# A change to a kernel

A Trainium2 kernel in raw Bass. Each change is traced through the code before it is run; then its result is given, and at the end why.

## The inputs

From the reference program:

~~~python
kernel_name = 'mk_metaformer_d2_conv_nchw256_r4_7bec02'
~~~

The reference program's inputs, by name, type and shape:

~~~text
x: float32 [16, 64, 16, 16]
L0_conv_w_qkv: float32 [768, 64]
L0_conv_w_out: float32 [64, 256]
L0_conv_b_out: float32 [64]
L0_ffn_W_gat: float32 [64, 16]
L0_ffn_att_src: float32 [4, 4]
L0_ffn_att_dst: float32 [4, 4]
L0_ffn_b_gat: float32 [16]
L0_ffn_ln_gamma: float32 [16]
L0_ffn_ln_beta: float32 [16]
L0_ffn_W1: float32 [4, 64, 128]
L0_ffn_b1: float32 [4, 128]
L0_ffn_W2: float32 [4, 128, 64]
L0_ffn_b2: float32 [4, 64]
L0_ffn_edge_index: int32 [2, 262144]
L1_conv_W_qkv: float32 [384, 64]
L1_conv_W_out: float32 [64, 128]
L1_conv_b_out: float32 [64]
L1_conv_g_norm: float32 [64]
L1_conv_g_out: float32 [64]
L1_ffn_Wg: float32 [64, 8]
L1_ffn_bg: float32 [8]
L1_ffn_W1: float32 [8, 64, 256]
L1_ffn_b1: float32 [8, 256]
L1_ffn_W2: float32 [8, 256, 64]
L1_ffn_b2: float32 [8, 64]
~~~

## The kernel

This version passes the check below. Parts that the changes do not touch are left out, as marked.

~~~python
from contextlib import ExitStack
import concourse.bass as bass
from concourse import mybir
F32 = mybir.dt.float32
BF16 = mybir.dt.bfloat16
I32 = mybir.dt.int32
ALU = mybir.AluOpType
ACT = mybir.ActivationFunctionType
X = mybir.AxisListType.X
RMAX = bass.bass_isa.ReduceOp.max
P = 128
B, C, HW = 16, 64, 256
NODES = B * HW
NT = NODES // P
QT = 8
NQ = NT // QT
QB = 4
HEADS, NE0 = 4, 4
F0 = HEADS * NE0
HID0 = 128
NE1, HID1 = 8, 256
NH1 = HID1 // P
RING = 8
# ... lines 24 to 32 left out
ITERS = GC // ITC
# ... lines 34 to 39 left out
G0 = NODES // XT0 // ITERS
OT = XT0 // P
LO = NODES // P
FV = F0 + HEADS
FS = HEADS + F0
FD = 2 * HEADS
FH = FV // 2
HEAD_DIM = 32
LN_C_EPS, LN_T_EPS, LN_EPS, RMS_EPS = 1e-6, 1e-5, 1e-5, 1e-12
SLOPE = 0.2
def metaformer(nc, ins, table_s, table_d, out):
    (x, w_qkv0, w_out0, b_out0, W_gat, att_src, att_dst, b_gat, ln_gamma, ln_beta, W1_0, b1_0, W2_0, b2_0,
     edges, w_qkv1, w_out1, b_out1, g_norm, g_out, Wg, bg, W1_1, b1_1, W2_1, b2_1) = ins
    with ExitStack() as ctx:
        def sb(name, shape, dt=F32):
            return ctx.enter_context(nc.sbuf_tensor(name, shape, dt))
        sems = {}
        def sem(name):
            if name not in sems:
                sems[name] = ctx.enter_context(nc.semaphore(name))
            return sems[name]
        PS = ctx.enter_context(nc.psum_tensor("PS", [P, 8, 512], F32))
        ident = sb("ident", [P, P])
        ident_b = sb("ident_b", [P, P], BF16)
        zeros = sb("zeros", [P, FH * LO])
        ones = sb("ones", [3, P], BF16)
        b2row = sb("b2row", [3, NE0 * C])
        b2bias = sb("b2bias", [3, NE0 * C], BF16)
        iota_i = sb("iota_i", [P, P], I32)
# ... lines 69 to 75 stand in the diff
        wqkv1 = sb("wqkv1", [P, 3, C])
        wo0 = sb("wo0", [C, 256])
        wo1 = sb("wo1", [C, P])
        b1r0 = sb("b1r0", [NE0, P])
        b1r1 = sb("b1r1", [NE1 * NH1, P])
        wkvT0 = sb("wkvT0", [C, 512])
        wqkvT1 = sb("wqkvT1", [C, 384])
        cols = sb("cols", [P, 3 * C + NE0 + NE1 * NH1])
        woT0 = cols[:, 0:2 * C].rearrange("p (g c) -> p g c", g=2)
        woT1 = cols[:, 2 * C:3 * C].rearrange("p (g c) -> p g c", g=1)
        b1c0 = cols[:, 3 * C:3 * C + NE0]
        b1c1 = cols[:, 3 * C + NE0:]
# ... lines 88 to 91 left out
        w2_0 = sb("w2_0", [HID0, NE0, C])
        b2x3 = sb("b2x3", [3 * NE1, C])
        b2s = sb("b2s", [3 * NE1, 3, C], BF16)
        pick = sb("pick", [3 * NE1, NE1, P], BF16)
# ... lines 96 to 99 left out
        gparts = sb("gparts", [P, NT, 3, NE1], BF16)
# ... lines 101 to 103 left out
        bo1 = sb("bo1", [P, C])
# ... lines 105 to 107 left out
        xt = sb("xt", [P, NT, C])
        xn = sb("xn", [P, NT, C])
        sq = sb("sq", [P, NT, C])
        num = sb("num", [P, 2, NT, FV])
        red = sb("red", [P, 8, NT])
# ... lines 113 to 118 left out
        big = sb("big", [P, 12800])
# ... lines 120 to 139 left out
        gT = wide[0:3 * NE1, 6144:8192].bitcast(BF16)
# ... lines 141 to 163 left out
        last = sb("last", [P, FS])
# ... lines 165 to 170 left out
        nod = sb("nod", [P, 6, NT, HEADS])
        cnt = sb("cnt", [P, NT])
        sc = sb("sc", [P, 4, NT, NE1])
        hid0 = xn[:, 0:XT0 * NE0 // C, :].rearrange("p t c -> p (t c)").rearrange("p (e n) -> p e n", e=NE0)
        block = ctx.enter_context(nc.Block())
# ... lines 176 to 182 stand in the diff
            a = ap.unsqueeze(axis)
            shape = list(a.shape)
            shape[axis] = n
            return a.broadcast_to(shape)
        def nth(it, a):
            return it * NB + (a + 1)
        def row(v, n=P):
            return v.unsqueeze(0).broadcast_to([n, v.shape[0]])
        @block.sync
        def _(sp):
# ... lines 193 to 204 left out
            ):
                sp.dma_start(dst, src).then_inc(sem("conv_weights_in"), 16)
# ... lines 207 to 217 left out
            ):
                sp.dma_start(dst, src).then_inc(sem("ffn0_weights_in"), 16)
# ... lines 220 to 226 left out
            ):
                sp.dma_start(dst, src).then_inc(sem("layer1_weights_in"), 16)
# ... lines 229 to 234 left out
            sp.dma_start(last[:, :], table_s[NODES - 1:NODES, :].broadcast_to([P, FS])).then_inc(sem("last_in"), 16)
            sp.wait_ge(sem("sums_read"), 1)
            for h in range(2):
                sp.dma_start(w1_1[C * h:C * (h + 1), :].rearrange("p (e n) -> p e n", e=NE1),
# ... lines 239 to 244 left out
                             ob[0:C, 512 * q:512 * (q + 1)].rearrange("c (b n) -> c b n", b=2)).then_inc(sem("y_out"), 16)
            sp.wait_ge(sem("y_out"), 128)
# ... lines 247 to 264 stand in the diff
                                        base=-NE1 * k, pattern=[[-1, NE1], [0, P]], channel_multiplier=1)\
                    .then_inc(sem("pick_steps"), 1)
            def split_weights():
# ... lines 268 to 272 left out
                def split(src, n, parts, r0, r1):
                    split_step(nc.gpsimd.tensor_copy(parts[0], src))
                    split_step(nc.gpsimd.tensor_tensor(r0, src, parts[0], ALU.subtract))
                    split_step(nc.gpsimd.tensor_copy(parts[1], r0))
                    split_step(nc.gpsimd.tensor_tensor(r1, r0, parts[1], ALU.subtract))
                    split_step(nc.gpsimd.tensor_copy(parts[2], r1))
                pool.wait_ge(sem("layer1_weights_in"), 144)
                n3 = 3 * NE1
                split(b2x3[:, :], C, [b2s[:, k, :] for k in range(3)], rsc[0:n3, 0, 0:C], rsc[0:n3, 1, 0:C])
                split(wg[:, :], NE1, [wg_s[:, k, :] for k in range(3)], rsc[:, 0, 0:NE1], rsc[:, 1, 0:NE1])
                split_step(nc.gpsimd.tensor_copy(wg_s[C:P, 2, :], wg_s[C:P, 0, :]))
                pool.wait_ge(sem("experts1_in"), 48)
                for k in range(4):
                    cs = slice(512 * k, 512 * (k + 1))
# ... lines 287 to 303 stand in the diff
            nc.gpsimd.partition_all_reduce(gmax[:, 1, :], gmax[:, 0, :], P, RMAX).then_inc(sem("score_all"), 1)
            def gathers(it, t):
# ... lines 306 to 325 left out
            with nc.gpsimd.If(left > 0):
                with nc.gpsimd.Fori(0, REST) as g:
                    pool.wait_ge(sem("decoded"), g + 2)
                    nc.gpsimd.sem_inc(sem("staging_seen"), 1)
                    with nc.gpsimd.Fori(0, ITERS) as t:
# ... lines 331 to 349 stand in the diff
            nc.scalar.copy(cols[:, 0:3 * C], PS[:, 6, 0:3 * C]).then_inc(sem("weights_made"), 1)
            nc.scalar.copy(cols[:, 3 * C:], PS[:, 6, 3 * C:3 * C + NE0 + NE1 * NH1]).then_inc(sem("weights_made"), 1)
            def channel_major(stage, scale=None):
                for k in range(8):
                    act.wait_ge(sem(f"{stage}_turned"), k + 1)
                    src = PS[0:C, 6 + k % 2, :]
                    dst = xc[:, 512 * k:512 * (k + 1)]
                    if scale is None:
                        ins = nc.scalar.copy(dst, src)
                    else:
                        ins = nc.scalar.activation(dst, src, ACT.Copy, scale=scale)
                    ins.then_inc(sem(f"{stage}_xc"), 1)
            def pixel_softmax(L, G, yscale=1.0):
                N = NQ * G
                for u in range(N + 1):
                    if u < N:
# ... lines 366 to 369 left out
                        for b in range(QB):
                            bank = 2 * (u % 2) + b // 2
                            nc.scalar.activation(ek[:, u % 2, HW * b:HW * (b + 1)],
                                                 PS[:, bank, HW * (b % 2):HW * (b % 2 + 1)],
                                                 ACT.Exp, bias=nmx[:, u, b:b + 1],
                                                 accum_out=ksum[:, g, QB * q + b:QB * q + b + 1])\
                                .then_inc(sem(f"{L}_kexp"), 1)
                    if u >= 1:
# ... lines 378 to 382 left out
                        nc.scalar.copy(ekt[:, v % 2, 4:8, :], PS[:, 5, :].rearrange("p (t n) -> p t n", n=P))\
                            .then_inc(sem(f"{L}_ekt_a"), 1)
                        act.wait_ge(sem(f"{L}_ymade"), v + 1)
                        nc.scalar.activation(Ys[L == "c1"][:, g, QB * q:QB * (q + 1), :],
                                             PS[0:C, 6, :].rearrange("p (b n) -> p b n", n=P), ACT.Copy, scale=yscale)\
                            .then_inc(sem(f"{L}_yv"), 1)
            channel_major("ln0")
            pixel_softmax("c0", 2)
            for h in range(2):
# ... lines 392 to 404 stand in the diff
                for a in range(NB):
                    edge_exps(t, a)
# ... lines 407 to 419 stand in the diff
                with nc.scalar.Fori(0, REST) as g:
                    with nc.scalar.Fori(0, ITERS) as t:
                        for a in range(NB):
# ... lines 423 to 428 stand in the diff
                nc.scalar.activation(qe(u), qe(u), ACT.Exp).then_inc(sem("q_exp"), 1)
                act.wait_ge(sem("q_turned"), u + 1)
                nc.scalar.copy(qc[:, 512 * u:512 * (u + 1)], PS[:, 2 + u % 2, :]).then_inc(sem("qc_made"), 1)
            pixel_softmax("c1", 1, gn1[:, 0:1])
# ... lines 433 to 455 stand in the diff
            pe.wait_ge(sem("ident_made"), 1)
            pe.wait_ge(sem("x_in"), 16)
            for q in range(NQ):
                if q >= 2:
                    pe.wait_ge(sem("xt_made"), q - 1)
                for i in range(QT):
                    t = QT * q + i
                    ins = tr(PS[:, q % 2, C * i:C * (i + 1)], xc[:, P * t:P * (t + 1)], ident[0:C, 0:C])
                ins.then_inc(sem("xt_turned"), 1)
            pe.wait_ge(sem("conv_weights_in"), 128)
            for g in range(4):
                ins = tr(PS[0:C, 4, P * g:P * (g + 1)], wkv0[:, g, :], ident[:, :])
# ... lines 468 to 476 left out
            tr(PS[:, 6, 3 * C + NE0:3 * C + NE0 + n1], b1r1[:, :], ident[0:n1, 0:n1]).then_inc(sem("weights_turned"), 1)
            def channel_major(stage, first):
                for k in range(8):
                    pe.wait_ge(sem(f"{stage}_xn"), k // 2 + 1)
                    if k >= 2:
                        pe.wait_ge(sem(f"{stage}_xc"), k - 1)
# ... lines 483 to 486 left out
                    ins.then_inc(sem(f"{stage}_turned"), 1)
            def keys_of(L, G, wk, stage, u):
                q, g = u // G, u % G
                pe.wait_ge(sem(f"{stage}_xc"), 2 * q + 2)
# ... lines 491 to 513 left out
            def attention(L, G, wk, wv, wo, stage):
                N = NQ * G
# ... lines 516 to 558 left out
            for t in range(NT):
                ins = mm(PS[:, t // 16, W24 * (t % 16):W24 * (t % 16 + 1)], xc[:, P * t:P * (t + 1)], wgat[:, :],
# ... lines 561 to 566 left out
            for k in range(2):
                mm(PS[:, k, 0:FH * LO], zeros[:, 0:P], zeros[:, :], start=True, stop=False)
            mm(PS[:, 2, 0:LO], zeros[:, 0:P], zeros[:, 0:LO], start=True, stop=False).then_inc(sem("sums_cleared"), 1)
            for name in ["prod_used"] * 2 + ["hist_used"] * HB:
# ... lines 571 to 577 stand in the diff
                                 start=False, stop=False, skip_group_check=True)
                ins.then_inc(sem("prod_used"), 1)
# ... lines 580 to 586 stand in the diff
                ins.then_inc(sem("hist_used"), 1)
            def hidden0(t, g, e):
                if e >= 2 or g >= 1:
                    pe.wait_ge(sem("h0_gelu"), t * (NE0 * G0) + (NE0 * g + e - 1))
                    nc.tensor.sem_inc(sem("h0_room"), 1)
                mm(PS[:, 3 + e % 2, 0:XT0], w1_0[:, e, :], xc[:, bass.ds(t * (XT0 * G0) + g * XT0, XT0)],
# ... lines 593 to 603 stand in the diff
                histogram(0, k)
# ... lines 605 to 617 stand in the diff
            with nc.tensor.If(left > 0):
                with nc.tensor.Fori(0, REST) as g:
# ... lines 620 to 622 left out
            for k in range(2):
                mm(PS[:, k, 0:FH * LO], zeros[:, 0:P], zeros[:, :], start=False, stop=True)
            mm(PS[:, 2, 0:LO], zeros[:, 0:P], zeros[:, 0:LO], start=False, stop=True)\
                .then_inc(sem("sums_made"), 1)
            channel_major("ln2", lambda: None)
# ... lines 628 to 655 left out
            for k in range(8):
                pe.wait_ge(sem("ln4_sum"), k // 2 + 1)
                if k >= 2:
                    pe.wait_ge(sem("x3_made"), k - 1)
# ... lines 660 to 663 left out
                for a in range(2):
# ... lines 665 to 667 left out
                    for i in range(4):
                        ins = tr(turned(j)[:, P * i:P * (i + 1)],
                                 xs[:, 4 * k + i, 2 * a:2 * a + 2, :].rearrange("p a c -> p (a c)"), ident_b[:, :])
# ... lines 671 to 674 left out
            for t in range(NT):
                for n, (a, k) in enumerate(PARTS):
# ... lines 677 to 692 stand in the diff
                    pe.wait_ge(sem("h1_gelu"), m - 2)
                for j, (a, w) in enumerate(PARTS):
# ... lines 695 to 706 stand in the diff
                    if n >= 2:
                        pe.wait_ge(sem("y_made"), n - 1)
                    for j in range(3):
                        mm(PS[0:C, 5 + n % 2, :], b2s[:, j, :], gT[:, 512 * n:512 * (n + 1)], start=(j == 0), stop=False)
                pe.wait_ge(sem("h1_gated"), m + 1)
                ins = mm(PS[0:C, 5 + n % 2, :], w2_1[:, k // NH1, k % NH1, :], ring[:, m % RING, :],
# ... lines 713 to 724 stand in the diff
            steps = [0]
            def then(ins):
                steps[0] += 1
                ins.then_inc(sem("dve_steps"), 1)
                dve.wait_ge(sem("dve_steps"), steps[0])
            for g in range(4):
                s = slice(32 * g, 32 * g + 32)
                if g == 0:
# ... lines 733 to 739 stand in the diff
            V.tensor_copy(ident_b[:, :], ident[:, :]).then_inc(sem("ident_b_made"), 1)
            for a in range(RB):
# ... lines 742 to 754 left out
            def decode(col):
# ... lines 756 to 765 left out
                yield V.tensor_scalar(dhi[:, :], k, -1.0, None, ALU.add)
                yield V.tensor_copy(dlo[:, :], lo_i)
            DECODE_STEPS = 8
            def edges_ready():
                V.tensor_reduce(flagf[:, 0:1], rows, X, ALU.max).then_inc(sem("rest_max"), 1)
# ... lines 771 to 774 left out
            def histogram_indices():
                raw = key2.bitcast(I32)
                then(V.tensor_scalar(raw, ebi[:, 1, :], P - 1, None, ALU.bitwise_and))
# ... lines 778 to 809 stand in the diff
            then(V.scalar_tensor_tensor(out=rows, in0=src_i, scalar=float(NODES), in1=dst_i, op0=ALU.mult, op1=ALU.add))
            then(V.scalar_tensor_tensor(out=key2, in0=dst_i, scalar=float(NODES) - 0.5, in1=live, op0=ALU.is_lt,
                                        op1=ALU.mult))
            then(V.scalar_tensor_tensor(out=rows, in0=rows, scalar=1.0, in1=key2, op0=ALU.add, op1=ALU.mult))
            def pixel_attention(L, G, between=lambda u: None):
                N = NQ * G
                for u in range(N + 3):
                    if u < N:
                        dve.wait_ge(sem(f"{L}_kmade"), u + 1)
                        V.tensor_reduce(nmx[:, u, :], PS[:, 2 * (u % 2):2 * (u % 2) + 2, :]
                                        .rearrange("p a (b n) -> p (a b) n", n=HW), X, ALU.max,
# ... lines 821 to 829 left out
                    if 2 <= u <= N + 1:
# ... lines 831 to 833 left out
                        V.tensor_tensor(ctxT[:, g, QB * q:QB * (q + 1), :],
                                        PS[:, 7, :].rearrange("p (b n) -> p b n", n=P), bc(blocks[:, :], 1, QB),
                                        ALU.mult).then_inc(sem(f"{L}_ctx"), 1)
                    if u >= 3:
# ... lines 838 to 845 left out
                        V.tensor_tensor(T[:, g, QB * q:QB * (q + 1), :],
                                        PS[:, 4, 0:QB * C].rearrange("p (b n) -> p b n", n=C),
                                        bc(r, 2, C), ALU.mult).then_inc(sem(f"{L}_t"), 1)
# ... lines 849 to 853 left out
            def add_attention(q):
                dve.wait_ge(sem("c0_out"), q + 1)
                T8 = slice(QT * q, QT * (q + 1))
                then(V.tensor_tensor(xt[:, T8, :], xt[:, T8, :], PS[:, q, :].rearrange("p (t c) -> p t c", c=C), ALU.add))
            dve.wait_ge(sem("ffn0_weights_in"), 144)
            then(V.tensor_tensor(attm[:, :, :], attr[:, :, :], bc(wgat[:, HEADS:FS], 1, 2), ALU.mult))
# ... lines 860 to 866 stand in the diff
            then(V.tensor_tensor(b2rest, b2row[:, :], b2parts[:, 0, :], ALU.subtract))
            then(V.tensor_copy(b2parts[:, 1, :], b2rest))
            then(V.tensor_tensor(b2parts[:, 2, :], b2rest, b2parts[:, 1, :], ALU.subtract))
            then(V.tensor_scalar(b2bias[:, :], b2parts[:, 0, :], ident[0:3, 0:1], None, ALU.mult))
            for k in range(1, 3):
                ins = V.scalar_tensor_tensor(out=b2bias[:, :], in0=b2parts[:, k, :], scalar=ident[0:3, k:k + 1],
                                             in1=b2bias[:, :], op0=ALU.mult, op1=ALU.add)
# ... lines 874 to 878 left out
            for k in range(2):
                src = PS[:, k, 0:16 * W24].rearrange("p (t f) -> p t f", f=W24)
                V.tensor_copy(tab_s[:, 16 * k:16 * (k + 1), :], src[:, :, 0:FS]).then_inc(sem("tables_read"), 1)
                V.tensor_copy(tab_d[:, 16 * k:16 * (k + 1), 0:HEADS], src[:, :, FS:W24]).then_inc(sem("tables_read"), 1)
# ... lines 883 to 887 left out
            V.scalar_tensor_tensor(out=tab_d[:, :, HEADS:FD], in0=nod[:, 4, :, :], scalar=SLOPE, in1=nod[:, 4, :, :],
                                   op0=ALU.mult, op1=ALU.max).then_inc(sem("tables_made"), 1)
            dve.wait_ge(sem("rest_all"), 1)
            V.tensor_scalar(flagi[:, :], flagf[:, 1:2], 0.5, None, ALU.is_gt).then_inc(sem("flag_made"), 1)
# ... lines 892 to 907 left out
            def one_hots(t, k):
# ... lines 909 to 911 left out
                V.tensor_tensor(hist_hi[h], bc(dhi_h[:, bass.ds(c, HC)], 1, P), iota_h[:, :, :],
                                ALU.is_equal).then_inc(sem("hist_made"), 1)
                V.tensor_tensor(hist_lo[h], bc(dlo_h[:, bass.ds(c, HC)], 1, LO), iota_h[:, 0:LO, :],
                                ALU.is_equal).then_inc(sem("hist_made"), 1)
            def edge_block(it, t, with_hist):
# ... lines 917 to 921 left out
                    dve.wait_ge(sem("dve_edge"), it * EDGE_STEPS + n[0])
# ... lines 923 to 929 stand in the diff
                    step(V.scalar_tensor_tensor(out=e2, in0=e1, scalar=SLOPE, in1=e1, op0=ALU.mult, op1=ALU.max))
# ... lines 931 to 937 left out
                    step(V.tensor_tensor(one_hi[:, b, :, :], bc(dhi[:, bass.ds(c0, EB)], 2, P), bc(iota[:, :], 1, EB),
                                         ALU.is_equal))
                    step(V.tensor_tensor(one_lo[:, b, :, :], bc(dlo[:, bass.ds(c0, EB)], 2, LO),
# ... lines 941 to 943 left out
                    V.tensor_tensor(v[:, :, 0:F0].rearrange("p j (h e) -> p j h e", e=NE0),
                                    gs[:, r, :, HEADS:FS].rearrange("p j (h e) -> p j h e", e=NE0),
                                    bc(v[:, :, F0:FV], 3, NE0), ALU.mult).then_inc(sem("rows_used"), 1)
# ... lines 947 to 989 left out
            tmp = num[:, 1, :, 0:F0]
            then(V.tensor_tensor(agg, agg, bc(gat_rows[:, 0, :], 1, NT), ALU.add))
            then(V.tensor_reduce(red[:, 0, :], agg, X, ALU.add))
            then(V.tensor_scalar(red[:, 1, :], red[:, 0, :], -1.0 / F0, None, ALU.mult))
            then(V.tensor_tensor(agg, agg, bc(red[:, 1, :], 2, F0), ALU.add))
            then(V.tensor_tensor(tmp, agg, agg, ALU.mult))
            then(V.tensor_reduce(red[:, 0, :], tmp, X, ALU.add))
            V.tensor_scalar(red[:, 2, :], red[:, 0, :], 1.0 / F0, LN_EPS, ALU.mult, ALU.add).then_inc(sem("gat_var"), 1)
            dve.wait_ge(sem("gat_rstd"), 1)
            then(V.tensor_tensor(agg, agg, bc(red[:, 3, :], 2, F0), ALU.mult))
            then(V.tensor_tensor(agg, agg, bc(gat_rows[:, 1, :], 1, NT), ALU.mult))
# ... lines 1001 to 1014 stand in the diff
                dve.wait_ge(sem(f"gate_exp{n}"), 1)
                then(V.scalar_tensor_tensor(out=sc[:, 2, :, 0:N], in0=sc[:, 3, :, 0:N], scalar=1.5,
                                            in1=sc[:, 2, :, 0:N], op0=ALU.is_lt, op1=ALU.mult))
                then(V.tensor_reduce(red[:, 5, :], sc[:, 2, :, 0:N], X, ALU.add))
                then(V.reciprocal(red[:, 6, :], red[:, 5, :]))
                g = sc[:, 3, :, 0:N]
                then(V.tensor_tensor(g, sc[:, 2, :, 0:N], bc(red[:, 6, :], 2, N), ALU.mult))
                if parts:
                    then(V.tensor_copy(gparts[:, :, 0, :], g))
                    then(V.tensor_tensor(sc[:, 1, :, :], g, gparts[:, :, 0, :], ALU.subtract))
# ... lines 1025 to 1033 stand in the diff
            def add_experts(q):
                T8 = slice(QT * q, QT * (q + 1))
                then(V.tensor_tensor(xt[:, T8, :], xt[:, T8, :], sq[:, T8, :], ALU.add))
# ... lines 1037 to 1048 stand in the diff
                    dve.wait_ge(sem("q_turned"), u - 3)
                src = PS[:, u % 2, :].rearrange("p (k d) -> p k d", d=HEAD_DIM)
                then(V.tensor_reduce(red[:, 4, 0:16], src, X, ALU.max))
                V.tensor_tensor(qe(u), src, bc(red[:, 4, 0:16], 2, HEAD_DIM), ALU.subtract).then_inc(sem("q_shifted"), 1)
                dve.wait_ge(sem("q_exp"), u + 1)
                then(V.tensor_reduce(red[:, 5, 0:16], qe(u), X, ALU.add))
                then(V.reciprocal(red[:, 6, 0:16], red[:, 5, 0:16]))
                V.tensor_tensor(qe(u), qe(u), bc(red[:, 6, 0:16], 2, HEAD_DIM), ALU.mult).then_inc(sem("q_soft"), 1)
            pixel_attention("c1", 1)
# ... lines 1058 to 1066 stand in the diff
                dve.wait_ge(sem("z_scaled"), q + 1)
# ... lines 1068 to 1074 stand in the diff
                dve.wait_ge(sem("ln4_xn"), q + 1)
                V.tensor_copy(xs[:, T8, 2, :], xn[:, T8, :])
                then(V.tensor_copy(xs[:, T8, 0, :], xn[:, T8, :]))
                then(V.tensor_tensor(sq[:, T8, :], xn[:, T8, :], xs[:, T8, 0, :], ALU.subtract))
                then(V.tensor_copy(xs[:, T8, 1, :], sq[:, T8, :]))
                V.tensor_tensor(xs[:, T8, 3, :], sq[:, T8, :], xs[:, T8, 1, :], ALU.subtract).then_inc(sem("xs_made"), 1)
# ... lines 1081 to 1087 stand in the diff
                V.tensor_tensor(y, y, PS[0:C, 5 + n % 2, :], ALU.add).then_inc(sem("y_made"), 1)
            for m in range(8 * NE1 * NH1):
                dve.wait_ge(sem("h1_gelu"), m + 1)
                dve.wait_ge(sem("g_spread"), m // NH1 + 1)
                h = ring[:, m % RING, :]
                V.tensor_tensor(h, h, PS[:, 3 + (m // NH1) % 2, :], ALU.mult).then_inc(sem("h1_gated"), 1)
                n, k = m // (NE1 * NH1), m % (NE1 * NH1)
                if n >= 1 and k == 6 or m == 8 * NE1 * NH1 - 1:
                    last_sum(n - 1 if m < 8 * NE1 * NH1 - 1 else n)
def leaky_steps(V, dst, tmp, a, b, guard):
    return (lambda: V.tensor_tensor(tmp, a, b, ALU.add),
# ... lines 1099 to 1120 left out
~~~

## The check

Each version is built for the chip and then run in the instruction-level simulator with its race detector on. The run must end, and the outputs must be finite and agree with the reference within bounds. A version can fail by a data race, a semaphore race, a deadlock, NaN or inf, wrong values, a read of memory that it has not written, or a refusal by the build. The simulator fills memory that was never written with NaN and refuses most reads of bytes that still belong to an earlier tile. The race detector takes semaphore waits and drains, with what follows from them, as order. Queue order serves between TensorE's matmuls and transposes, except in the row-tile case below; on another engine it does not order a compute instruction's write after an earlier compute instruction's read, whatever the distance. It also counts as data races, when nothing orders them, two engines on one PSUM bank and 32-partition quadrant, reads included; two matmuls from different row tiles of one tiling mode into one bank and quadrant; and two Pool instructions in which different Q7 cores both read or both write the same 16 partitions, the cores being counted from each operand's start partition. A wait on an engine's compute instruction covers its earlier compute instructions. Most reads of SBUF or PSUM bytes last written under another tensor's name are refused, padding included.

## Change 1, to the kernel above

~~~diff
--- before.py
+++ after.py
@@ -69,7 +69,6 @@
         iota = sb("iota", [P, P])
         iota_h = sb("iota_h", [P, P, HC], BF16)
         blocks = sb("blocks", [P, P])
-        before = sb("before", [P, NE1, NE1])
         mhalf = sb("mhalf", [P, NT])
         wkv0 = sb("wkv0", [P, 4, C])
         wq0 = sb("wq0", [P, 2, C])
@@ -176,7 +175,7 @@
         def turned(j):
             return PS[:, 2 + j % 4, 0:256].bitcast(BF16)
         def gates_turned(k):
-            return PS[0:3 * NE1, k % 2, :].bitcast(BF16)
+            return PS[0:3 * NE1, 5 + k % 2, :].bitcast(BF16)
         def qe(u):
             return big[:, 4096 + 512 * (u % 4):4096 + 512 * (u % 4 + 1)].rearrange("p (k d) -> p k d", d=HEAD_DIM)
         def bc(ap, axis, n):
@@ -247,18 +246,15 @@
         @block.gpsimd
         def _(pool):
             nc.gpsimd.memset(ident[:, :], 0.0).then_inc(sem("const0"), 1)
-            nc.gpsimd.memset(before[:, :, :], 1.0).then_inc(sem("const0"), 1)
             nc.gpsimd.iota(iota_i[:, :], [[1, P]], base=0, channel_multiplier=0).then_inc(sem("const0"), 1)
             nc.gpsimd.memset(zeros[:, :], 0.0).then_inc(sem("zeros_made"), 1)
             nc.gpsimd.memset(ones[:, :], 1.0).then_inc(sem("ones_made"), 1)
             nc.gpsimd.memset(pick[:, :, :], 0.0).then_inc(sem("pick_steps"), 1)
             nc.gpsimd.memset(keys[:, GC + EC:], 0.0).then_inc(sem("pad_made"), 1)
             nc.gpsimd.memset(mhalf[:, :], -0.5).then_inc(sem("zeros_made"), 1)
-            pool.wait_ge(sem("const0"), 3)
+            pool.wait_ge(sem("const0"), 2)
             nc.gpsimd.affine_select(out=ident[:, :], in_=ident[:, :], compare_op=ALU.not_equal, fill=1.0, base=0,
                                     pattern=[[-1, P]], channel_multiplier=1).then_inc(sem("ident_made"), 1)
-            nc.gpsimd.affine_select(out=before[:, :, :], in_=before[:, :, :], compare_op=ALU.is_gt, fill=0.0, base=0,
-                                    pattern=[[1, NE1], [-1, NE1]], channel_multiplier=0).then_inc(sem("before_made"), 1)
             for k in range(3):
                 pool.wait_ge(sem("pick_steps"), k + 1)
                 nc.gpsimd.affine_select(out=pick[:, :, :], in_=pick[:, :, :], compare_op=ALU.not_equal, fill=1.0,
@@ -287,17 +283,31 @@
                     split(w1_1[:, cs], 512, [w1s[:, j, cs] for j in range(3)], rsc[:, 0, :], rsc[:, 1, :])
                     split_step(nc.gpsimd.tensor_copy(w1s[C:P, 2, cs], w1s[C:P, 0, cs]))
                 nc.gpsimd.memset(rsc[:, 0, 0:1], 0.0).then_inc(sem("weights_split"), 1)
-            def inverse_roots(stage, q):
-                pool.wait_ge(sem(f"{stage}_var"), q + 1)
-                nc.gpsimd.tensor_tensor(red[:, 3, QT * q:QT * (q + 1)], red[:, 2, QT * q:QT * (q + 1)], mhalf[:, 0:QT],
-                                        ALU.pow).then_inc(sem(f"{stage}_rstd"), 1)
+            ps = [0]
+            def root_step(ins):
+                ps[0] += 1
+                ins.then_inc(sem("root_steps"), 1)
+                pool.wait_ge(sem("root_steps"), ps[0])
+            def inverse_roots(stage, scale, eps, then_rms=False):
+                tt = nc.gpsimd.tensor_tensor
+                for q in range(NQ):
+                    pool.wait_ge(sem(f"{stage}_sq"), q + 1)
+                    ss, var, r, w = (red[:, k, QT * q:QT * (q + 1)] for k in (0, 2, 3, 4))
+                    root_step(nc.gpsimd.tensor_scalar(var, ss, scale, eps, ALU.mult, ALU.add))
+                    last = tt(r, var, mhalf[:, 0:QT], ALU.pow)
+                    if then_rms:
+                        root_step(last)
+                        root_step(tt(w, r, r, ALU.mult))
+                        root_step(tt(w, w, ss, ALU.mult))
+                        root_step(nc.gpsimd.tensor_scalar(w, w, 1.0, RMS_EPS, ALU.mult, ALU.add))
+                        root_step(tt(w, w, mhalf[:, 0:QT], ALU.pow))
+                        last = tt(r, r, w, ALU.mult)
+                    last.then_inc(sem(f"{stage}_rstd"), 1)
             pool.wait_ge(sem("zeros_made"), 2)
-            for q in range(NQ):
-                inverse_roots("ln0", q)
+            inverse_roots("ln0", 1.0 / C, LN_C_EPS)
             pool.wait_ge(sem("conv_weights_in"), 128)
             nc.gpsimd.tensor_tensor(xt[:, :, :], xt[:, :, :], bc(bo0[:, :], 1, NT), ALU.add).then_inc(sem("bias_added"), 1)
-            for q in range(NQ):
-                inverse_roots("ln1", q)
+            inverse_roots("ln1", 1.0 / C, LN_T_EPS)
             pool.wait_ge(sem("rest_max"), 1)
             nc.gpsimd.partition_all_reduce(flagf[:, 1:2], flagf[:, 0:1], P, RMAX).then_inc(sem("rest_all"), 1)
             pool.wait_ge(sem("score_max"), 1)
@@ -331,19 +341,23 @@
                         gathers((g + 1) * ITERS + t, t)
             pool.wait_ge(sem("gat_var"), 1)
             nc.gpsimd.tensor_tensor(red[:, 3, :], red[:, 2, :], mhalf[:, :], ALU.pow).then_inc(sem("gat_rstd"), 1)
-            for stage in ("ln2", "ln2r"):
-                for q in range(NQ):
-                    inverse_roots(stage, q)
+            inverse_roots("ln2", 1.0 / C, LN_C_EPS, then_rms=True)
             split_weights()
-            for stage in ("ln3r", "ln4"):
-                for q in range(NQ):
-                    inverse_roots(stage, q)
+            inverse_roots("ln3r", 1.0, RMS_EPS)
+            inverse_roots("ln4", 1.0 / C, LN_T_EPS)
         @block.scalar
         def _(act):
             for q in range(NQ):
                 act.wait_ge(sem("xt_turned"), q + 1)
                 nc.scalar.copy(xt[:, QT * q:QT * (q + 1), :],
                                PS[:, q % 2, :].rearrange("p (t c) -> p t c", c=C)).then_inc(sem("xt_made"), 1)
+            def squares(stage):
+                for q in range(NQ):
+                    act.wait_ge(sem(f"{stage}_centred"), q + 1)
+                    for t in range(QT * q, QT * (q + 1)):
+                        ins = nc.scalar.activation(sq[:, t, :], xn[:, t, :], ACT.Square, accum_out=red[:, 0, t:t + 1])
+                    ins.then_inc(sem(f"{stage}_sq"), 1)
+            squares("ln0")
             act.wait_ge(sem("weights_turned"), 3)
             nc.scalar.copy(wkvT0[:, :], PS[0:C, 4, :]).then_inc(sem("weights_made"), 1)
             nc.scalar.copy(wqkvT1[:, :], PS[0:C, 5, 0:384]).then_inc(sem("weights_made"), 1)
@@ -392,13 +406,14 @@
                 act.wait_ge(sem("c0_mmade"), h + 1)
                 nc.scalar.copy(MT[:, 8 * h:8 * (h + 1), :], PS[0:C, 6 + h, :].rearrange("p (b n) -> p b n", n=C))\
                     .then_inc(sem("c0_mt"), 1)
+            squares("ln1")
             channel_major("ln1")
             for k in range(2):
                 act.wait_ge(sem("node_scores"), k + 1)
                 nc.scalar.activation(nod[:, 2 + k, :, :], nod[:, k, :, :], ACT.Exp).then_inc(sem("node_exps"), 1)
             def edge_exps(it, a):
                 act.wait_ge(sem("edge_scores"), nth(it, a))
-                act.wait_ge(sem("const0"), 3)
+                act.wait_ge(sem("const0"), 2)
                 nc.scalar.activation(val[:, a % 2, :, F0:FV], es[:, a % 2, 2, :, :], ACT.Exp)\
                     .then_inc(sem("edge_exps"), 1)
             with nc.scalar.Fori(0, ITERS) as t:
@@ -407,13 +422,13 @@
                     g, part = a * G0 // NB, a % (NB // G0)
                     for e in range(2 * part, 2 * part + 2) if part < 2 else ():
                         act.wait_ge(sem("h0_made"), t * (NE0 * G0) + (NE0 * g + e + 1))
-                        act.wait_ge(sem("const0"), 3)
+                        act.wait_ge(sem("const0"), 2)
                         nc.scalar.activation(hid0[:, e, :], PS[:, 3 + e % 2, 0:XT0], ACT.Gelu,
                                              bias=b1c0[:, e:e + 1]).then_inc(sem("h0_gelu"), 1)
                     for i in range(OT) if part == 2 else ():
                         act.wait_ge(sem("o0_made"), t * (OT * G0) + (OT * g + i + 1))
                         nc.scalar.copy(wide[:, bass.ds(t * (XT0 * 2 * G0) + (g * OT + i) * (NE0 * C), NE0 * C)],
-                                       PS[:, 5 + i % 2, 0:NE0 * C]).then_inc(sem("oute_made"), 1)
+                                       PS[:, 5 + i % 3, 0:NE0 * C]).then_inc(sem("oute_made"), 1)
             act.wait_ge(sem("flag_made"), 1)
             left = nc.scalar.value_load(flagi[0:1, 0:1], min_val=0, max_val=1)
             with nc.scalar.If(left > 0):
@@ -423,6 +438,7 @@
                             edge_exps((g + 1) * ITERS + t, a)
             act.wait_ge(sem("gate_in0"), 1)
             nc.scalar.activation(sc[:, 2, :, 0:NE0], sc[:, 1, :, 0:NE0], ACT.Exp).then_inc(sem("gate_exp0"), 1)
+            squares("ln2")
             channel_major("ln2", gn1[:, 0:1])
             for u in range(8):
                 act.wait_ge(sem("q_shifted"), u + 1)
@@ -433,23 +449,29 @@
             def copy_out(k):
                 act.wait_ge(sem("x3_turned"), k + 1)
                 nc.scalar.copy(ob[0:C, 512 * k:512 * (k + 1)], PS[0:C, k % 2, :]).then_inc(sem("x3_made"), 1)
+            squares("ln3r")
+            squares("ln4")
             for k in range(8):
                 copy_out(k)
                 for a in range(2):
                     act.wait_ge(sem("xs_turned"), 2 * k + a + 1)
                     nc.scalar.copy(xst[:, a, 512 * k:512 * (k + 1)], turned(2 * k + a)).then_inc(sem("xst_made"), 1)
-            act.wait_ge(sem("gate_in1"), 1)
-            nc.scalar.activation(sc[:, 2, :, :], sc[:, 1, :, :], ACT.Exp).then_inc(sem("gate_exp1"), 1)
-            for k in range(4):
-                act.wait_ge(sem("g_turned"), k + 1)
-                nc.scalar.copy(gT[:, 1024 * k:1024 * (k + 1)], gates_turned(k)).then_inc(sem("gT_made"), 1)
-            for m in range(8 * NE1 * NH1):
+            def hidden_gelu(m):
                 act.wait_ge(sem("h1_made"), m + 1)
                 if m >= RING:
                     act.wait_ge(sem("h1_used"), m - RING + 1)
                 k = m % (NE1 * NH1)
                 nc.scalar.activation(ring[:, m % RING, :], PS[:, m % 3, :], ACT.Gelu,
                                      bias=b1c1[:, k:k + 1]).then_inc(sem("h1_gelu"), 1)
+            for m in range(RING):
+                hidden_gelu(m)
+            act.wait_ge(sem("gate_in1"), 1)
+            nc.scalar.activation(sc[:, 2, :, :], sc[:, 1, :, :], ACT.Exp).then_inc(sem("gate_exp1"), 1)
+            for k in range(4):
+                act.wait_ge(sem("g_turned"), k + 1)
+                nc.scalar.copy(gT[:, 1024 * k:1024 * (k + 1)], gates_turned(k)).then_inc(sem("gT_made"), 1)
+            for m in range(RING, 8 * NE1 * NH1):
+                hidden_gelu(m)
         @block.tensor
         def _(pe):
             mm, tr = nc.tensor.matmul, nc.tensor.transpose
@@ -571,7 +593,7 @@
                 mm(PS[:, 7, 0:P], zeros[:, 0:P], zeros[:, 0:P], start=True, stop=True).then_inc(sem(name), 1)
             def scatter(it, a):
                 pe.wait_ge(sem("prod_made"), nth(it, a))
-                pe.wait_ge(sem("const0"), 3)
+                pe.wait_ge(sem("const0"), 2)
                 for j in range(EB):
                     for k in range(2):
                         ins = mm(PS[:, k, 0:FH * LO], one_hi[:, a % 2, j, :], prod[:, a % 2, j, FH * k:FH * (k + 1), :],
@@ -580,7 +602,7 @@
             def histogram(it, k):
                 h = (k + HP) % HB
                 pe.wait_ge(sem("hist_made"), it * (2 * HI) + 2 * (k + HP + 1))
-                pe.wait_ge(sem("const0"), 3)
+                pe.wait_ge(sem("const0"), 2)
                 for c in range(HC):
                     ins = mm(PS[:, 2, 0:LO], hist_hi[h][:, :, c], hist_lo[h][:, :, c],
                              start=False, stop=False, skip_group_check=True)
@@ -593,11 +615,11 @@
                    start=True, stop=True).then_inc(sem("h0_made"), 1)
             def second0(t, g, i):
                 pe.wait_ge(sem("h0_gelu"), t * (NE0 * G0) + NE0 * (g + 1))
-                if i >= 2 or g >= 1:
-                    pe.wait_ge(sem("oute_made"), t * (OT * G0) + (OT * g + i - 1))
-                mm(PS[:, 5 + i % 2, 0:NE0 * C], ones[:, :], b2bias[:, :], start=True, stop=False, skip_group_check=True)
+                if i >= 3 or g >= 1:
+                    pe.wait_ge(sem("oute_made"), t * (OT * G0) + (OT * g + i - 2 if i >= 3 else OT * g))
+                mm(PS[:, 5 + i % 3, 0:NE0 * C], ones[:, :], b2bias[:, :], start=True, stop=False, skip_group_check=True)
                 for e in range(NE0):
-                    ins = mm(PS[:, 5 + i % 2, C * e:C * (e + 1)], hid0[:, e, P * i:P * (i + 1)], w2_0[:, e, :],
+                    ins = mm(PS[:, 5 + i % 3, C * e:C * (e + 1)], hid0[:, e, P * i:P * (i + 1)], w2_0[:, e, :],
                              start=False, stop=(e == NE0 - 1), skip_group_check=True)
                 ins.then_inc(sem("o0_made"), 1)
             for k in range(-HP, 0):
@@ -605,13 +627,13 @@
             with nc.tensor.Fori(0, ITERS) as t:
                 for a in range(NB):
                     g, part = a * G0 // NB, a % (NB // G0)
-                    for n in range(2):
-                        hidden0(t, g, 2 * part + n) if part < 2 else second0(t, g, n)
+                    for n in range(2) if part < 2 else ():
+                        hidden0(t, g, 2 * part + n)
+                    for n in range(OT) if part == 2 else ():
+                        second0(t, g, n)
                     for k in range(HB):
                         histogram(t, a * HB + k)
                     scatter(t, a)
-                    for n in range(2, OT) if part == 2 else ():
-                        second0(t, g, n)
                 pe.wait_ge(sem("oute_made"), t * (OT * G0) + OT * G0)
             pe.wait_ge(sem("flag_made"), 1)
             left = nc.tensor.value_load(flagi[0:1, 0:1], min_val=0, max_val=1)
@@ -677,16 +699,6 @@
                     ins = mm(PS[:, 7, NE1 * t:NE1 * (t + 1)], xst[:, a, P * t:P * (t + 1)], wg_s[:, k, :],
                              start=(n == 0), stop=(n == 2))
             ins.then_inc(sem("logits_made"), 1)
-            pe.wait_ge(sem("gates1"), 1)
-            pe.wait_ge(sem("x3_made"), 8)
-            for k in range(4):
-                if k >= 2:
-                    pe.wait_ge(sem("gT_made"), k - 1)
-                for i in range(8):
-                    ins = tr(gates_turned(k)[:, P * i:P * (i + 1)],
-                             gparts[:, 8 * k + i, :, :].rearrange("p a e -> p (a e)"), ident_b[:, :])
-                ins.then_inc(sem("g_turned"), 1)
-            pe.wait_ge(sem("gT_made"), 4)
             def hidden1(m):
                 n, k = m // (NE1 * NH1), m % (NE1 * NH1)
                 if m >= 3:
@@ -695,12 +707,12 @@
                     ins = mm(PS[:, m % 3, :], w1s[:, w, P * k:P * (k + 1)], xst[:, a, 512 * n:512 * (n + 1)],
                              start=(j == 0), stop=(j == 2))
                 ins.then_inc(sem("h1_made"), 1)
-                if k % NH1 == 0:
-                    g = m // NH1
-                    if g >= 2:
-                        pe.wait_ge(sem("h1_gated"), NH1 * (g - 1))
-                    mm(PS[:, 3 + g % 2, :], pick[:, k // NH1, :], gT[:, 512 * n:512 * (n + 1)],
-                       start=True, stop=True).then_inc(sem("g_spread"), 1)
+            def spread(g):
+                if g >= 2:
+                    pe.wait_ge(sem("h1_gated"), NH1 * (g - 1))
+                n = g // NE1
+                mm(PS[:, 3 + g % 2, :], pick[:, g % NE1, :], gT[:, 512 * n:512 * (n + 1)],
+                   start=True, stop=True).then_inc(sem("g_spread"), 1)
             def second1(m):
                 n, k = m // (NE1 * NH1), m % (NE1 * NH1)
                 if k == 0:
@@ -713,12 +725,26 @@
                          start=False, stop=(k == NE1 * NH1 - 1))
                 ins.then_inc(sem("h1_used"), 1)
             M1 = 8 * NE1 * NH1
-            LAG = 4
-            for m in range(M1 + LAG):
-                if m < M1:
-                    hidden1(m)
-                if m >= LAG:
-                    second1(m - LAG)
+            pe.wait_ge(sem("x3_made"), 8)
+            for m in range(RING):
+                hidden1(m)
+            pe.wait_ge(sem("gates1"), 1)
+            for k in range(4):
+                if k >= 2:
+                    pe.wait_ge(sem("gT_made"), k - 1)
+                for i in range(8):
+                    ins = tr(gates_turned(k)[:, P * i:P * (i + 1)],
+                             gparts[:, 8 * k + i, :, :].rearrange("p a e -> p (a e)"), ident_b[:, :])
+                ins.then_inc(sem("g_turned"), 1)
+            pe.wait_ge(sem("gT_made"), 4)
+            for g in range(2):
+                spread(g)
+            for m in range(M1):
+                second1(m)
+                if m + RING < M1:
+                    hidden1(m + RING)
+                if m % NH1 == 1 and m // NH1 + 2 < M1 // NH1:
+                    spread(m // NH1 + 2)
         @block.vector
         def _(dve):
             V = nc.vector
@@ -733,7 +759,7 @@
                     then(V.memset(blocks[:, :], 0.0))
                 ins = V.memset(blocks[s, s], 1.0)
             then(ins)
-            dve.wait_ge(sem("const0"), 3)
+            dve.wait_ge(sem("const0"), 2)
             then(V.tensor_copy(iota[:, :], iota_i[:, :]))
             V.tensor_copy(iota_h[:, :, :], bc(iota[:, :], 2, HC)).then_inc(sem("iota_made"), 1)
             dve.wait_ge(sem("ident_made"), 1)
@@ -778,32 +804,26 @@
                 then(V.scalar_tensor_tensor(out=dhi_h[:, :], in0=live, scalar=256.0, in1=raw, op0=ALU.mult, op1=ALU.add))
                 then(V.tensor_scalar(raw, ebi[:, 1, :], 7, None, ALU.logical_shift_right))
                 then(V.tensor_copy(dlo_h[:, :], raw))
-            def sums(q, src):
+            def sums(q, src, stage):
                 T8 = slice(QT * q, QT * (q + 1))
                 then(V.tensor_reduce(red[:, 0, T8], src[:, T8, :], X, ALU.add))
                 then(V.tensor_scalar(red[:, 1, T8], red[:, 0, T8], -1.0 / C, None, ALU.mult))
-                then(V.tensor_tensor(xn[:, T8, :], src[:, T8, :], bc(red[:, 1, T8], 2, C), ALU.add))
-            def squares(q, src, stage, scale, eps):
-                T8 = slice(QT * q, QT * (q + 1))
-                then(V.tensor_tensor(sq[:, T8, :], src[:, T8, :], src[:, T8, :], ALU.mult))
-                then(V.tensor_reduce(red[:, 0, T8], sq[:, T8, :], X, ALU.add))
-                V.tensor_scalar(red[:, 2, T8], red[:, 0, T8], scale, eps, ALU.mult, ALU.add)\
-                    .then_inc(sem(f"{stage}_var"), 1)
+                V.tensor_tensor(xn[:, T8, :], src[:, T8, :], bc(red[:, 1, T8], 2, C), ALU.add)\
+                    .then_inc(sem(f"{stage}_centred"), 1)
             def scaled(q, stage, signal):
                 T8 = slice(QT * q, QT * (q + 1))
                 dve.wait_ge(sem(f"{stage}_rstd"), q + 1)
                 V.tensor_tensor(xn[:, T8, :], xn[:, T8, :], bc(red[:, 3, T8], 2, C), ALU.mult)\
                     .then_inc(sem(signal), 1)
-            def layer_norm(stage, eps, ready, signal=None, after=None):
+            def layer_norm(stage, ready, after=None):
                 for q in range(NQ):
                     ready(q)
                     if after:
                         after(q)
-                    sums(q, xt)
-                    squares(q, xn, stage, 1.0 / C, eps)
+                    sums(q, xt, stage)
                 for q in range(NQ):
-                    scaled(q, stage, signal or f"{stage}_xn")
-            layer_norm("ln0", LN_C_EPS, lambda q: dve.wait_ge(sem("xt_made"), q + 1))
+                    scaled(q, stage, f"{stage}_xn")
+            layer_norm("ln0", lambda q: dve.wait_ge(sem("xt_made"), q + 1))
             dve.wait_ge(sem("edges_in"), 16)
             src_i, dst_i = ebi[:, 0, :], ebi[:, 1, :]
             V.tensor_scalar(live, src_i, float(NODES - 1) - 0.5, None, ALU.is_lt)
@@ -860,7 +880,7 @@
             for k, c in ((0, 0), (1, FS)):
                 V.tensor_reduce(wgat[:, c:c + HEADS], attm[:, k, :].rearrange("p (h e) -> p h e", e=NE0), X, ALU.add)\
                     .then_inc(sem("wgat_made"), 1)
-            layer_norm("ln1", LN_T_EPS, add_attention)
+            layer_norm("ln1", add_attention)
             edges_ready()
             histogram_indices()
             then(V.tensor_copy(b2parts[:, 0, :], b2row[:, :]))
@@ -923,7 +943,7 @@
                 for a in range(NB):
                     b, r = a % 2, a % RB
                     dve.wait_ge(sem(f"rows_in{r}"), it * (32 * EB * NB // RB) + 32 * EB * (a // RB + 1))
-                    dve.wait_ge(sem("const0"), 3)
+                    dve.wait_ge(sem("const0"), 2)
                     e1, e2, e3 = (es[:, b, k, :, :] for k in range(3))
                     step(V.tensor_tensor(e1, gs[:, r, :, 0:HEADS], gd[:, r, :, 0:HEADS], ALU.add))
                     settle()
@@ -1001,14 +1021,17 @@
             then(V.tensor_tensor(agg, agg, bc(gat_rows[:, 2, :], 1, NT), ALU.add))
             then(V.tensor_reduce(sc[:, 0, :, 0:NE0], agg.rearrange("p t (h e) -> p t e h", e=NE0), X, ALU.add))
             then(V.tensor_scalar(sc[:, 0, :, 0:NE0], sc[:, 0, :, 0:NE0], 1.0 / HEADS, None, ALU.mult))
-            def gates(n, N, s1, s2, parts=False):
+            def gates(n, N, tmp, parts=False):
                 s = sc[:, 0, :, 0:N]
-                over = s1.rearrange("p (t e j) -> p t e j", e=N, j=N)
-                same = s2.rearrange("p (t e j) -> p t e j", e=N, j=N)
-                V.tensor_tensor(over, bc(s, 2, N), bc(s, 3, N), ALU.is_gt)
-                then(V.tensor_tensor(same, bc(s, 2, N), bc(s, 3, N), ALU.is_equal))
-                then(V.tensor_tensor(same, same, bc(before[:, 0:N, 0:N], 1, NT), ALU.mult))
-                then(V.tensor_tensor(over, over, same, ALU.add))
+                over = tmp.rearrange("p (t e j) -> p t e j", e=N, j=N)
+                for j in range(N):
+                    sj = s[:, :, j:j + 1]
+                    ins = V.tensor_tensor(over[:, :, 0:j + 1, j], sj.broadcast_to([P, NT, j + 1]), s[:, :, 0:j + 1],
+                                          ALU.is_gt)
+                    if j + 1 < N:
+                        ins = V.tensor_tensor(over[:, :, j + 1:, j], sj.broadcast_to([P, NT, N - 1 - j]),
+                                              s[:, :, j + 1:], ALU.is_ge)
+                then(ins)
                 then(V.tensor_reduce(sc[:, 3, :, 0:N], over, X, ALU.add))
                 then(V.tensor_reduce(red[:, 4, :], s, X, ALU.max))
                 V.tensor_tensor(sc[:, 1, :, 0:N], s, bc(red[:, 4, :], 2, N), ALU.subtract).then_inc(sem(f"gate_in{n}"), 1)
@@ -1025,9 +1048,8 @@
                     then(V.tensor_copy(gparts[:, :, 1, :], sc[:, 1, :, :]))
                     V.tensor_tensor(gparts[:, :, 2, :], sc[:, 1, :, :], gparts[:, :, 1, :], ALU.subtract)\
                         .then_inc(sem("gates1"), 1)
-            dve.wait_ge(sem("before_made"), 1)
             gate_tmp = num[:, :, :, :].rearrange("p a t f -> p (a t f)")
-            gates(0, NE0, gate_tmp[:, 0:512], gate_tmp[:, 512:1024])
+            gates(0, NE0, gate_tmp[:, 0:512])
             dve.wait_ge(sem("oute_made"), NT)
             then(V.tensor_tensor(oute[:, :, :, :], oute[:, :, :, :], bc(sc[:, 3, :, 0:NE0], 3, C), ALU.mult))
             then(V.tensor_reduce(sq[:, :, :], oute[:, :, :, :].rearrange("p t e c -> p t c e"), X, ALU.add))
@@ -1037,12 +1059,7 @@
             dve.wait_ge(sem("layer1_weights_in"), 144)
             then(V.tensor_scalar(gn1[:, :], gn1[:, :], float(C) ** 0.5, None, ALU.mult))
             then(V.tensor_scalar(go1[:, :], go1[:, :], float(C) ** 0.5, None, ALU.mult))
-            layer_norm("ln2", LN_C_EPS, add_experts, "ln2_centred")
-            for q in range(NQ):
-                dve.wait_ge(sem("ln2_centred"), q + 1)
-                squares(q, xn, "ln2r", 1.0, RMS_EPS)
-            for q in range(NQ):
-                scaled(q, "ln2r", "ln2_xn")
+            layer_norm("ln2", add_experts)
             for u in range(8):
                 dve.wait_ge(sem("q_made"), u + 1)
                 if u >= 4:
@@ -1058,9 +1075,8 @@
             for q in range(NQ):
                 dve.wait_ge(sem("c1_out"), q + 1)
                 T8 = slice(QT * q, QT * (q + 1))
-                then(V.tensor_tensor(xn[:, T8, :], PS[:, q, :].rearrange("p (t c) -> p t c", c=C),
-                                     bc(bo1[:, :], 1, QT), ALU.add))
-                squares(q, xn, "ln3r", 1.0, RMS_EPS)
+                V.tensor_tensor(xn[:, T8, :], PS[:, q, :].rearrange("p (t c) -> p t c", c=C),
+                                bc(bo1[:, :], 1, QT), ALU.add).then_inc(sem("ln3r_centred"), 1)
             for q in range(NQ):
                 scaled(q, "ln3r", "z_scaled")
             def add_attention1(q):
@@ -1068,7 +1084,7 @@
                 T8 = slice(QT * q, QT * (q + 1))
                 then(V.tensor_tensor(sq[:, T8, :], xn[:, T8, :], bc(go1[:, :], 1, QT), ALU.mult))
                 then(V.tensor_tensor(xt[:, T8, :], xt[:, T8, :], sq[:, T8, :], ALU.add))
-            layer_norm("ln4", LN_T_EPS, add_attention1, after=lambda q: V.memset(red[:, 7, 0:1], 0.0)
+            layer_norm("ln4", add_attention1, after=lambda q: V.memset(red[:, 7, 0:1], 0.0)
                        .then_inc(sem("ln4_sum"), 1))
             for q in range(NQ):
                 T8 = slice(QT * q, QT * (q + 1))
@@ -1081,7 +1097,7 @@
             dve.wait_ge(sem("logits_made"), 1)
             then(V.tensor_tensor(sc[:, 0, :, :], PS[:, 7, 0:NE1 * NT].rearrange("p (t e) -> p t e", e=NE1),
                                  bc(bgb[:, :], 1, NT), ALU.add))
-            gates(1, NE1, big[:, 0:2048], big[:, 2048:4096], parts=True)
+            gates(1, NE1, sq[:, :, :].rearrange("p t c -> p (t c)"), parts=True)
             def last_sum(n):
                 dve.wait_ge(sem("h1_used"), NE1 * NH1 * (n + 1))
                 y = ob[0:C, 512 * n:512 * (n + 1)]
~~~

### Trace

1. Hunks in diff order.
   - `before` is dropped.
   - `gates_turned` moves from banks 0/1 to 5/6.
   - `const0` falls from three increments to two, and the printed waits follow.
   - Pool's `inverse_roots` now computes variance from `red` row 0, plus an RMS factor in row 4.
   - ACT gains `squares`, writing `sq` and `red[:, 0]`.
   - `second0` rotates over banks 5, 6, 7 and issues all its `OT` blocks before the histograms.
   - Layer 1 runs eight `hidden1` before the gates, `spread` is separate, and the lag becomes `RING`.
   - DVE loses its squares, and `gates` compares column by column in one scratch, which is `sq` for layer 1.

2. `const0`. The remaining increments are `memset(ident)` and `iota`, total 2. The printed waits in Pool, ACT, PE and DVE all say 2. If a left-out line waits for 3 it would hang; no such line is printed. `before_made` had one printed waiter, also removed.

3. `squares` for q=0. DVE writes `red[:,0,0:8]`, waits, writes row 1, waits, writes `xn[:,0:8]` and increments `_centred`. ACT waits for 1, then eight Square instructions write `sq[:,t,:]` and `red[:,0,t:t+1]`; the last increments `_sq`. Does this overwrite `red[:,0]` while DVE still reads it? No: the row-1 read was followed by `then` before the centring. Meanwhile DVE at q=1 writes columns 8:16, which are disjoint. At q=3 the same holds with columns 24:32.

4. Can `scaled` rewrite `xn` under ACT's read? It waits `_rstd` ≥ q+1, which Pool raises after `_sq` ≥ q+1, which ACT raises on its last Square. A wait on that instruction covers the seven before it. That same chain orders DVE's own unwaited centring write before the scaling.

5. Pool steps: `var` is followed by `root_step`, so the `pow` reads landed data. In ln2, `r`, `w=r*r`, `w*ss`, `+eps`, `pow` are each waited. The final factor is r·(r²·ss+eps)^-0.5, and Σ(xn·r)² = r²·ss, so it equals the old two-stage scaling. Operands are SBUF fp32 in `[P,8]`, with no PSUM, so they are legal for Pool. The local name `last` shadows the tensor only inside the function.

6. Row 4 shared with DVE: `gates(0)` reads `red[:,4,:]` before `gate_in0`, and DVE then waits `gate_exp0`. Pool writes row 4 only after `ln2_sq`, which follows DVE's centring. The next DVE write is `red[:, 4, 0:16]` in the query loop, after `scaled` has waited for all four `ln2_rstd`. Ordered both ways.

7. `sq` across stages. `add_experts(q)` reads `sq[T8]` with `then` before the centring that releases ACT. `add_attention1` writes `sq` after DVE waited `ln3r_rstd`, hence after ACT's ln3r squares, and its read is waited before `ln4_centred`. The split loop writes `sq` after `ln4_rstd`. The ln0 bias add on `xt` by Pool comes after four `ln0_sq`, hence after DVE's reads of `xt`.

8. ACT placement, as a deadlock question. ln0 squares need only `xt_made`, raised by the loop above. ln1 squares follow the `c0_mt` copies, which precede `c0_out`. ln2 squares follow `gate_exp0`, which DVE needs earlier. The ln3r and ln4 squares stand before `copy_out(0)`; DVE's ln4 waits on `z_scaled` and `ln4_rstd`, neither needing `x3_made`. No cycle.

9. `second0`, taking OT=4 (XT0's line is left out, but its output fits one bank and the tiling of `oute` is unchanged). i=0,1,2 take banks 5,6,7; i=3 takes bank 5 and waits `8t+4g+1`-style counts, `OT*g + 1`, the copy of i=0. At g≥1, i<3 waits `OT*g`, all earlier copies. At the next t, g=0 has no wait for i<3, but the loop ends with a wait for `t*(OT*G0)+OT*G0`. ACT uses the same `5 + i % 3`. Bank 7's previous contents are the dummy matmuls and ln1's `xc` copies; the table matmuls read `xc`, and its last piece was ACT's bank 7 copy.

10. Does PE now hang in slot part 2? `second0(…,3)` waits for ACT's copy of i=0, behind `edge_exps(t,a)`, hence `edge_scores` of slot a. PE's `histogram` and `scatter` of slot a come later. The DVE score step needs rows and its own earlier blocks: those need scatter(a−3) and histogram slots. PE has used HP+a·HB histograms before slot a, so the ring of HB lets DVE make through slot a's last one. Where DVE places `one_hots` is left out, but nothing within that range waits for slot a itself. The scores do not read `prod`. No cycle appears in the printed lines.

11. `hid0` reuse: ACT's gelu for g+1 waits `h0_made`, a PE instruction after all four `second0` of g. Closed.

12. Gates ranking. Old: s_j > s_e, or equal with `before` = 1 where e−j>0. New: rows e≤j use is_gt, rows e>j use is_ge. Same predicate, every column covered; for j=N−1 only the first write, of N rows. Sizes are 32·4·4=512 and 32·8·8=2048, exactly `sq`. `then(ins)` on the last write covers the others. Old reads of `sq` (the last `xs` subtraction, unwaited by DVE) lie before `xs_made`, and DVE waits `logits_made`, which comes through PE's transposes, ACT's `xst_made` and the logits. `agg` in the first scratch was read by a reduce with `then`.

13. Layer 1 head. `x3_made` 8 frees banks 0/1; bank 2 and banks 3–5 of `turned` were copied by ACT before the logits could read all of `xst`. `hidden1(7)` waits `h1_gelu` 5, and ACT's first eight gelus need no `h1_used`. ACT then meets `gate_in1`, which DVE raises from bank 7 without needing PE. PE waits `gates1`, turns into banks 5/6 with `gT_made` k−1 for reuse, then waits 4, freeing both for `second1`.

14. Does early gelu clobber live data in `ring`? Its definition is left out. The old gate scratch in `big`, the one printed DVE user during that span, was moved to `sq`. Earlier DVE users end before `xs_made`, hence before `h1_made`.

15. Main loop. m=0: `second1(0)` needs `h1_gated` 1 (spread 0 done), then `hidden1(8)` waits `h1_gelu` 6, available. ACT's gelu 8 waits `h1_used` 1, given. m=1: `spread(2)` waits `h1_gated` 2, already met. m=4 needs g=2, issued at m=1. Middle, m=32: bank 5, `y_made` ≥1 from `last_sum(0)`, run by DVE at m=22. End: `hidden1(127)` at m=119, `spread(63)` at m=123, DVE's `last_sum(7)` waits `h1_used` 128, given by `second1(127)`. Spread banks 3/4: reuse waits 2(g−1), exactly the readers of g−2.

16. Nothing found fails. The riskiest new access is the early `ring` and bank 0–2 traffic beside the gates, closed by `pe.wait_ge(sem("x3_made"), 8)` and the scratch move to `sq`; next is the earlier i=3 wait in the edge loop. Left-out lines (a `const0` wait, the `ring` alias, DVE's one-hot order) hold the residual doubt. The forecast is a pass.

Verdict before the run: it passes the check (chance of passing: 86 in 100).

### Result

The version passed the check.

## Why change 1 passed

A near version deadlocked:

~~~text
DeadlockException: Deadlock detected!
simulate(): machine quiescent with 52 timeline(s) still parked — deadlock:
  core 0 I-1767: parked on SemWait { wait: SyncWait { sync_type: semaphore, id: 195, ant_name: Some("g_turned"), wait_mode: sem_ge_imm, wait_value: Some(1), wait_reg: None }, receive_overhead_ns: 8 }
  core 0 I-4291: parked on SemWait { wait: SyncWait { sync_type: semaphore, id: 198, ant_name: Some("h1_gelu"), wait_mode: sem_ge_imm, wait_value: Some(1), wait_reg: None }, receive_overhead_ns: 29 }
[cut]
~~~

From that version to this one:

~~~diff
--- before.py
+++ after.py
@@ -457,10 +457,5 @@
                     act.wait_ge(sem("xs_turned"), 2 * k + a + 1)
                     nc.scalar.copy(xst[:, a, 512 * k:512 * (k + 1)], turned(2 * k + a)).then_inc(sem("xst_made"), 1)
-            act.wait_ge(sem("gate_in1"), 1)
-            nc.scalar.activation(sc[:, 2, :, :], sc[:, 1, :, :], ACT.Exp).then_inc(sem("gate_exp1"), 1)
-            for k in range(4):
-                act.wait_ge(sem("g_turned"), k + 1)
-                nc.scalar.copy(gT[:, 1024 * k:1024 * (k + 1)], gates_turned(k)).then_inc(sem("gT_made"), 1)
-            for m in range(8 * NE1 * NH1):
+            def hidden_gelu(m):
                 act.wait_ge(sem("h1_made"), m + 1)
                 if m >= RING:
@@ -469,4 +464,13 @@
                 nc.scalar.activation(ring[:, m % RING, :], PS[:, m % 3, :], ACT.Gelu,
                                      bias=b1c1[:, k:k + 1]).then_inc(sem("h1_gelu"), 1)
+            for m in range(RING):
+                hidden_gelu(m)
+            act.wait_ge(sem("gate_in1"), 1)
+            nc.scalar.activation(sc[:, 2, :, :], sc[:, 1, :, :], ACT.Exp).then_inc(sem("gate_exp1"), 1)
+            for k in range(4):
+                act.wait_ge(sem("g_turned"), k + 1)
+                nc.scalar.copy(gT[:, 1024 * k:1024 * (k + 1)], gates_turned(k)).then_inc(sem("gT_made"), 1)
+            for m in range(RING, 8 * NE1 * NH1):
+                hidden_gelu(m)
         @block.tensor
         def _(pe):
~~~

The layer 1 head could most easily have broken. PE now issues `for m in range(RING): hidden1(m)` before `pe.wait_ge(sem("gates1"), 1)` and the transposes that raise `g_turned`. From m = 3, `hidden1` waits `h1_gelu` ≥ m-2, because only banks 0 to 2 hold hidden results. So ACT must run its GELUs before it blocks on the gates.

The line that does this is ACT's `for m in range(RING): hidden_gelu(m)`, placed ahead of `act.wait_ge(sem("gate_in1"), 1)`. PE's `hidden1(7)` needs `h1_gelu` 5, and those eight GELUs supply it. None of them waits on `h1_used`, since m < RING. Both engines then move on to the gates together.

The near version kept ACT's gate exponent and the four `g_turned` copies ahead of every GELU. Its message shows waits for `g_turned` ≥ 1 and for `h1_gelu` ≥ 1. The first fits ACT's first `gT` copy. The second fits PE's `hidden1(3)` and equally DVE's first `dve.wait_ge(sem("h1_gelu"), m + 1)`; the message does not name the engines. PE cannot reach the transposes without a GELU, and ACT cannot reach a GELU without the transposes. The deciding rule comes from the code: each engine's stream passes its waits in program order, so the two orders must agree.

On a chip. No chip run of this version is shown, and a pass in the simulator leaves that open.

The trace in hindsight. The forecast was right. Step 13 decided it: it places ACT's first eight GELUs before `gate_in1` and counts `h1_gelu` 5 for `hidden1(7)`. It has one false clause, that DVE raises `gate_in1` "without needing PE": DVE first waits for PE's `logits_made`, which PE issues before `hidden1(0)`, so no cycle follows. Step 16 ranks bank and `ring` traffic as riskiest, while the near run shows the sharper danger was ACT's order. Steps 2, 9, 10 and 14 rest partly on left-out lines: other `const0` waits, OT=4, the place of `one_hots`, and the alias of `ring`. The pass settles these for the simulator.

To carry over. When work on one engine is hoisted above a wait, and its buffer reuse waits on a second engine, check that the second engine's stream performs the matching work before its own wait on what the first engine now issues later.
